# Zero-column test for the class codes moved from the Vector engine to the Scalar engine, with new code values and an earlier statistics and normalise schedule

A Trainium2 kernel in raw Bass, reviewed for correctness before it was run.

## The reference

~~~python
import numpy as np
import jax
import jax.numpy as jnp
def _softmax(x, axis=-1):
    return jax.nn.softmax(x, axis=axis)
def _gelu(x):
    return jax.nn.gelu(x, approximate=True)
def _silu(x):
    return jax.nn.silu(x)
def _sigmoid(x):
    return jax.nn.sigmoid(x)
def _layernorm(x, axis=-1, eps=1e-05):
    m = jnp.mean(x, axis=axis, keepdims=True)
    v = jnp.var(x, axis=axis, keepdims=True)
    return (x - m) / jnp.sqrt(v + eps)
def _scatter_add(tgt, idx, src, axis=0):
    return tgt.at[idx].add(src)
def _segment_sum(src, seg, n):
    return jax.ops.segment_sum(src, seg, n)
kernel_name = 'mk_adj_preln_d1_adj_r2_001c57'
def setup_inputs(seed: int=0):
    np.random.seed(seed)
    _w = jnp.asarray
    def _rec_inputs():
        import jax
        import jax.numpy as jnp
        _gk = jax.random.key(seed)
        x = 7.22e-05 + 1 * jax.random.normal(jax.random.fold_in(_gk, 1), (32, 256, 1024), jnp.float32)
        _a = jax.random.bernoulli(jax.random.fold_in(_gk, 2), 0.03125, (256, 256))
        _a = jnp.logical_or(_a, jnp.swapaxes(_a, -1, -2))
        _a = jnp.logical_or(_a, jnp.eye(256, dtype=bool))
        _af = _a.astype(jnp.float32)
        _af = _af * jax.random.uniform(jax.random.fold_in(_gk, 3), (256, 256), jnp.float32, 0.05, 0.0885215)
        adj = _af
        return (x, adj)
    x, adj = _rec_inputs()
    def _L0_gnn_setup():
        import jax, jax.numpy as jnp
        import numpy as np
        B, S, N = (8, 256, 1024)
        HID = 256
        K = 8
        def _construct_adj(x, k):
            Bn, Sn, Nn = x.shape
            fv = x.mean(axis=1)
            nf = fv / jnp.linalg.norm(fv, axis=1, keepdims=True)
            sim = nf[:, :, None] * nf[:, None, :]
            kk = min(k, Nn - 1)
            _, idx = jax.lax.top_k(sim, kk + 1)
            idx = idx[..., 1:]
            b_ix = jnp.arange(Bn)[:, None, None]
            r_ix = jnp.arange(Nn)[None, :, None]
            adj = jnp.zeros((Bn, Nn, Nn), x.dtype).at[b_ix, r_ix, idx].set(1.0)
            adj = jnp.maximum(adj, jnp.swapaxes(adj, 1, 2))
            d = jnp.arange(Nn)
            adj = adj.at[:, d, d].set(1.0)
            return adj
        def _gc(x, adj, W, b):
            deg = adj.sum(axis=2, keepdims=True)
            deg = jnp.where(deg == 0, jnp.ones_like(deg), deg)
            h = x @ W.T + b
            return jnp.einsum('bij,bjh->bih', adj / deg, h)
        key = jax.random.key(seed)
        k0, k1, k2 = jax.random.split(key, 3)
        x = jax.random.normal(k0, (B, S, N), jnp.float32)
        W1 = jax.random.normal(k1, (HID, S), jnp.float32) * 0.02
        b1 = jnp.zeros((HID,), jnp.float32)
        W2 = jax.random.normal(k2, (S, HID), jnp.float32) * 0.02
        b2 = jnp.zeros((S,), jnp.float32)
        return {'x': x, 'W1': W1, 'b1': b1, 'W2': W2, 'b2': b2}
    _L0_gnn_all = _L0_gnn_setup()
    _L0_gnn_in = {k: v for k, v in _L0_gnn_all.items() if k in ('b1', 'b2')}
    del _L0_gnn_all
    return {'x': x, 'adj': adj, 'L0_gnn_b1': _L0_gnn_in['b1'], 'L0_gnn_b2': _L0_gnn_in['b2']}
def reference(x, adj, L0_gnn_b1, L0_gnn_b2):
    import jax
    import jax.numpy as jnp
    def _L0_gnn_ref(x, W1, b1, W2, b2):
        import jax, jax.numpy as jnp
        import numpy as np
        B, S, N = (8, 256, 1024)
        HID = 256
        K = 8
        def _construct_adj(x, k):
            Bn, Sn, Nn = x.shape
            fv = x.mean(axis=1)
            nf = fv / jnp.linalg.norm(fv, axis=1, keepdims=True)
            sim = nf[:, :, None] * nf[:, None, :]
            kk = min(k, Nn - 1)
            _, idx = jax.lax.top_k(sim, kk + 1)
            idx = idx[..., 1:]
            b_ix = jnp.arange(Bn)[:, None, None]
            r_ix = jnp.arange(Nn)[None, :, None]
            adj = jnp.zeros((Bn, Nn, Nn), x.dtype).at[b_ix, r_ix, idx].set(1.0)
            adj = jnp.maximum(adj, jnp.swapaxes(adj, 1, 2))
            d = jnp.arange(Nn)
            adj = adj.at[:, d, d].set(1.0)
            return adj
        def _gc(x, adj, W, b):
            deg = adj.sum(axis=2, keepdims=True)
            deg = jnp.where(deg == 0, jnp.ones_like(deg), deg)
            h = x @ W.T + b
            return jnp.einsum('bij,bjh->bih', adj / deg, h)
        adj = _construct_adj(x, K)
        xr = jnp.swapaxes(x, 1, 2)
        h = jax.nn.relu(_gc(xr, adj, W1, b1))
        h = _gc(h, adj, W2, b2)
        return jnp.swapaxes(h, 1, 2)
    h = jnp.maximum(_layernorm(x, axis=-1), 0.0)
    x = x + _L0_gnn_ref(h, adj, L0_gnn_b1, adj, L0_gnn_b2)
    return x
_drawn_inputs = setup_inputs
def setup_inputs(seed=0):
    import zlib
    import numpy as np
    out = dict(_drawn_inputs(seed))
    spreads = {'L0_gnn_b1': (0.0, 0.341), 'L0_gnn_b2': (0.0, 0.1)}
    factors = {}
    for name, (base, spread) in spreads.items():
        noise = np.random.default_rng([zlib.crc32(name.encode()), seed]).standard_normal(out[name].shape)
        drawn = base * np.exp(spread * noise) if base else spread * noise
        out[name] = jnp.asarray(drawn.astype(out[name].dtype))
    for name, factor in factors.items():
        out[name] = (out[name] * factor).astype(out[name].dtype)
    return out
~~~

## The kernel before

This version passed the check below.

Parts that the change does not touch are left out, as marked.

~~~python
from contextlib import ExitStack
import numpy as np
import concourse.bass as bass
from concourse import mybir
F32 = mybir.dt.float32
F32R = mybir.dt.float32r
BF16 = mybir.dt.bfloat16
U32 = mybir.dt.uint32
ALU = mybir.AluOpType
ACT = mybir.ActivationFunctionType
AX_X = mybir.AxisListType.X
P = 128
KF = 2
S = KF * P
N = 1024
H = 512
G = 4
NX = 4
NR = 3
NH = 8
LEAD = 8
RB = 8
K_TOP = 8
NCLS = 8
NSRC = 9
T_MARK = -1e-30
M_MARK = -4.0
PAST = -5.0
BIG = -(2.0 ** 120)
C_COMMON, C_STATIC = 4, 6
D0 = float(K_TOP + 1)
def class_tables():
    bits = [(c & 1, 1 - (c >> 2), (c >> 1) & 1) for c in range(NCLS)]
    pick = np.array([[(1 - zc) * ms + zc * es for _, ms, es in bits] for zc, _, _ in bits], np.float32)
    adj = np.maximum(pick, pick.T)
    own = 1.0 - np.diag(adj)
    return adj, own
COLS = {}
def constants(n_groups):
    adj, own = class_tables()
    keep_own = np.diag(np.where(np.isin(np.arange(NCLS), (C_COMMON, C_STATIC)), 0.0, own))
    part = np.arange(P)
    row, quad = part % 32, part // 32
    base = np.zeros((P, n_groups))
    for k in range(n_groups):
        base[:, k] = (k * G + quad) * N + np.where((row >= 8) & (row < 16), row - 7, 0)
    parts = [
        ("cls", np.where(row < 16, row % 8, -1.0)[:, None]),
        ("less", np.where((row >= 8) & (row < 16), -1.0, 0.0)[:, None]),
        ("adj", np.tile(adj.reshape(1, -1), (P, 1))),
        ("keep_own", np.tile(keep_own.reshape(1, -1), (P, 1))),
        ("own", np.tile(own[None], (P, 1))),
        ("adj_common", np.tile(adj[None, :, C_COMMON] * D0, (P, 1))),
        ("adj_static", np.tile(adj[None, :, C_STATIC], (P, 1))),
        ("pick_n", np.array([[float(p % 32 < NCLS and (p // 32) * NCLS + p % 32 == q) for q in range(G * NCLS)]
                             for p in range(P)])),
        ("pick_k", (row[:, None] == np.arange(K_TOP)[None]).astype(np.float32)),
        ("base", base),
        ("ident", np.eye(P)),
        ("ones", np.ones((P, P))),
    ]
    at = 0
    for name, a in parts:
        COLS[name] = (at, at + a.shape[1])
        at += a.shape[1]
    small = np.concatenate([a for _, a in parts], 1).astype(np.float32)
    hidden = (row < NCLS) & (row != C_COMMON) & (row != C_STATIC)
    mask = np.where(hidden[:, None], BIG, 0.0) * np.ones((1, P))
    return small, mask.astype(np.float32)
def build(nc, x, x_t, w_t, b1, b2, small, staged, out):
    NB = x.shape[0]
    LAST = NB - 1
    GROUPS = NB // G
    S_WID = small.shape[1]
    with ExitStack() as ctx:
        def sb(name, shape, dt=F32):
            return ctx.enter_context(nc.sbuf_tensor(name, shape, dt))
        def pb(name, shape, dt=F32):
            return ctx.enter_context(nc.psum_tensor(name, shape, dt))
        def sem(name):
            return ctx.enter_context(nc.semaphore(name))
# ... lines 82 to 88 left out
        r_lo = sb("r_lo", [P, KF, N], F32R)
        fv = sb("fv", [P, N + 8])
        code = sb("code", [P, N], BF16)
        code_r = sb("code_r", [P, N], BF16)
        onehot = sb("onehot", [P, 2, 2, N], F32R)
        w = sb("w", [P, KF, S])
        w_hi = sb("w_hi", [P, KF, S], F32R)
        w_lo = sb("w_lo", [P, KF, S], F32R)
        cst = sb("cst", [P, S_WID])
        mask = sb("mask", [P, P], F32R)
        bias1 = sb("bias1", [P, KF])
        bias2 = sb("bias2", [P, KF])
        stats = sb("stats", [P, 2, KF, 2, 6])
        mv = sb("mv", [P, 2, KF, 2])
        std = sb("std", [P, KF])
        unit = sb("unit", [P, 2])
        eps = sb("eps", [P, 1])
        rstd = sb("rstd", [P, KF, RB])
        nmean = sb("nmean", [P, KF, RB])
        h_tot = sb("h_tot", [P, KF, RB])
        best = sb("best", [P, 8])
        dst = sb("dst", [P, G])
        first = sb("first", [P, 8])
        found = sb("found", [P, 8], U32)
        picked = sb("picked", [P, 8])
        node = sb("node", [P, 1])
        rows = sb("rows", [P, 1], U32)
        xg = sb("xg", [P, S])
        cnt = sb("cnt", [P, 1])
        beside = sb("beside", [P, 2])
        cnt_d = sb("cnt_d", [P, G * NCLS])
        mix = sb("mix", [P, 2, G, NCLS, NSRC])
        rdeg = sb("rdeg", [P, 2, G, NCLS])
        rdeg2 = sb("rdeg2", [P, 2, G])
# ... lines 123 to 129 left out
        ps = [pb(f"ps{u}", [P, H]) for u in range(6)]
        aux = pb("aux", [P, 2 * H])
        V2 = aux[:, 0:P]
        XT = aux[:, H:H + S].rearrange("p (k q e) -> p k q e", k=KF, q=G)
        XT0 = aux[:, H - S:H].rearrange("p (k q e) -> p k q e", k=KF, q=G)
        X1 = aux[:, H + S:H + S + KF * G * NCLS].rearrange("p (m g c) -> p m g c", m=KF, g=G)
        at = H + S + KF * G * NCLS
        DEG = aux[:, at:at + G * NCLS].rearrange("p (g c) -> p g c", g=G)
        RDS = aux[:, at + 32:at + 32 + G]
        SUMS = aux[:, at + 40:at + 40 + KF * G * 3].rearrange("p (k s g) -> p k s g", k=KF, s=3)
        PICK = aux[:, at + 64:at + 64 + K_TOP]
        STAT = aux[:, at + 72:at + 72 + K_TOP]
        ZERO = aux[:, at + 80:at + 81]
        NBC = aux[:, 2 * H - G * NCLS:2 * H]
# ... lines 144 to 224 left out
        def _(sp):
# ... lines 226 to 244 left out
            sp.dma_start(bias2[:], b2).then_inc(bias_loaded, 16)
            for b in range(NX, LEAD):
                load_x(b)
            for b in range(NR):
                load_res(b)
            for b in range(LEAD, LEAD + NX - 1):
                load_x(b)
            for t in range(NB):
                if t + LEAD + NX - 1 < NB:
                    load_x(t + LEAD + NX - 1)
                if t < LAST:
                    sp.wait_ge(out_ready, 4 * t + 4)
                    sp.dma_start(out_v[t], res[:, t % NR]).then_inc(stored[t % NR], 16)
                else:
                    for i in range(4):
                        n, m = half_of(i // 2), i % 2
                        sp.wait_ge(out_ready, 4 * t + i + 1)
                        sp.dma_start(out_v[t, :, m, n], res[:, t % NR, m, n]).then_inc(stored[t % NR], 16)
                if t + NR < NB:
                    load_res(t + NR)
            for i in range(NR):
                sp.wait_ge(stored[i], 16 * ((NB - 1 - i) // NR + 1) + (48 if i == LAST % NR else 0))
        @block.scalar
        def _(act):
            def root(b):
                act.wait_ge(stats_ready, b + 1)
                nc.scalar.activation(std[:], mv[:, b % 2, :, 1], ACT.Sqrt, bias=eps[:]).then_inc(std_ready, 1)
            def normalise(b, kf):
                a, e = b % NH, b % RB
                if kf == 0:
                    act.wait_ge(norm_ready, b + 1)
                    if b >= NH:
                        act.wait_ge(hlo_ready, nth(b - NH, 1))
                last = nc.scalar.activation(
                    hb[:, a, kf], xin[:, b % NX, kf], ACT.Relu, bias=nmean[:, kf, e:e + 1],
                    scale=rstd[:, kf, e:e + 1], accum_out=h_tot[:, kf, e:e + 1])
                if kf == KF - 1:
                    last.then_inc(h_ready, 1)
                elif b == G - 1:
                    last.then_inc(h_part, 1)
            def take_sums(k):
                act.wait_ge(fv_done, 2 * k + 1)
                if k > 0:
                    act.wait_ge(code_ready, 3 * k)
                nc.scalar.activation(fv[:, 1:H + 1], aux[:, 0:H], ACT.Copy).then_inc(fv_copied, 1)
                act.wait_ge(fv_done, 2 * k + 2)
                nc.scalar.activation(fv[:, H + 1:N], aux[:, H:N - 1], ACT.Copy).then_inc(fv_copied, 1)
                nc.scalar.activation(fv[:, 0:1], aux[:, N - 1:N], ACT.Copy).then_inc(fv_copied, 1)
            def split_h(b, h):
                n = half_of(h)
                act.wait_ge(h_ready, b + 1)
                if b > 0:
                    act.wait_ge(h_used, nth(b - 1, h))
                nc.scalar.activation(h_hi[:, :, n], hb[:, b % NH, :, n], ACT.Copy).then_inc(hhi_ready, 1)
            def relu(b, h, m):
                k, g, e = b // G, b % G, b % RB
                gp = k % 2
                bank = pair1(b, h)
                if m == 0:
                    if h == 0:
                        act.wait_ge(beta_ready, k + 1)
                    if b > 0:
                        act.wait_ge(rlo_ready, nth(b - 1, h))
                act.wait_ge(l1_done, 2 * nth(b, h) - 1 + m)
                com = dict(bias=beta[:, gp, m, g, 0:1], scale=1.0 / (D0 * D0))
                if h == 0:
                    nc.scalar.activation(r[:, m, K_TOP:H], bank[m][:, K_TOP:H], ACT.Relu,
                                         accum_out=src2[:, m, e, C_COMMON:C_COMMON + 1], **com)
                    last = nc.scalar.activation(
                        r[:, m, 0:K_TOP], bank[m][:, 0:K_TOP], ACT.Relu, bias=beta[:, gp, m, g, 1:2],
                        scale=rdeg2[:, gp, g:g + 1], accum_out=src2[:, m, e, C_STATIC:C_STATIC + 1])
                else:
                    last = nc.scalar.activation(r[:, m, H:N], bank[m][:], ACT.Relu,
                                                accum_out=src2[:, m, e, NCLS:NSRC], **com)
                last.then_inc(r_ready, 1)
            def first_unit():
                for m in range(KF):
                    relu(0, 0, m)
                    act.wait_ge(r_ready, m + 1)
                    nc.scalar.activation(r_hi[:, m, 0:H], r[:, m, 0:H], ACT.Copy).then_inc(
                        rhi_part if m == 0 else rhi_ready, 1)
            def split_r(b, h):
                n = half_of(h)
                act.wait_ge(r_ready, 2 * nth(b, h))
                if b > 0:
                    act.wait_ge(l2_done, 2 * nth(b - 1, h))
                nc.scalar.activation(r_hi[:, :, n], r[:, :, n], ACT.Copy).then_inc(rhi_ready, 1)
            act.wait_ge(unit_ready, 1)
            nc.scalar.activation(unit[:, 1:2], unit[:, 0:1], ACT.Sqrt)
            for b in range(G):
                root(b)
                normalise(b, 0)
                normalise(b, 1)
            root(4)
            split_h(0, 0)
            take_sums(0)
            split_h(0, 1)
            normalise(4, 0)
            root(5)
            normalise(4, 1)
            split_h(1, 0)
            split_h(1, 1)
            normalise(5, 0)
            normalise(5, 1)
            first_unit()
            root(6)
            relu(0, 1, 0)
            relu(0, 1, 1)
            split_r(0, 1)
            normalise(6, 0)
            normalise(6, 1)
            for t in range(LAST):
                if 0 < t < NB - LEAD:
                    normalise(t + LEAD, 0)
                    normalise(t + LEAD, 1)
                relu(t + 1, 0, 0)
                relu(t + 1, 0, 1)
                split_r(t + 1, 0)
                if t == 0:
                    root(7)
                if group_at(t, 0) is not None:
                    take_sums(group_at(t, 0))
                if t + 2 < NB:
                    split_h(t + 2, 0)
                if t == 0:
                    normalise(7, 0)
                    normalise(7, 1)
                    root(LEAD)
                if t == 1:
                    root(LEAD + 2)
                relu(t + 1, 1, 0)
                relu(t + 1, 1, 1)
                split_r(t + 1, 1)
                if t == 0:
                    take_sums(1)
                if t + 2 < NB:
                    split_h(t + 2, 1)
                if t == 0:
                    normalise(LEAD, 0)
                    normalise(LEAD, 1)
                if t == 1:
                    root(LEAD + 3)
                elif t != 2 and t + LEAD + 1 < NB:
                    root(t + LEAD + 1)
        @block.gpsimd
        def _(pool):
            def products(b):
                e, gp, g = b % RB, (b // G) % 2, b % G
                shape = [P, KF, NCLS, NSRC]
                pool.wait_ge(mix_ready, b // G + 1)
                pool.wait_ge(r_ready, 2 * nth(b, 1))
                if b > 0:
                    pool.wait_ge(src3_ready, b)
                nc.gpsimd.tensor_tensor(
                    prod[:], src2[:, :, e].unsqueeze(2).broadcast_to(shape),
                    mix[:, gp, g].unsqueeze(1).broadcast_to(shape), ALU.mult).then_inc(prod_ready, 1)
            def split_h(b, h, between=None):
                n = half_of(h)
                pool.wait_ge(hhi_ready, nth(b, h))
                for kf in range(KF):
                    if kf == 1 and between is not None:
                        products(between)
                    last = nc.gpsimd.tensor_tensor(h_lo[:, kf, n], hb[:, b % NH, kf, n], h_hi[:, kf, n].bitcast(F32),
                                                   ALU.subtract)
                last.then_inc(hlo_ready, 1)
            def split_r(b, h):
                n = half_of(h)
                for kf in range(KF):
                    if b == 0 and h == 0 and kf == 0:
                        pool.wait_ge(rhi_part, 1)
                    else:
# ... lines 416 to 426 left out
            def tables(k):
# ... lines 428 to 439 left out
                nc.gpsimd.tensor_tensor(
                    mx, mx, c_("keep_own").rearrange("p (c s) -> p c s", c=NCLS).unsqueeze(1).broadcast_to(shape),
                    ALU.add).then_inc(pool_group, 1)
                pool.wait_ge(pool_group, 4 * k + 3)
                nc.gpsimd.tensor_tensor(
# ... lines 445 to 459 left out
            for t in range(-1, LAST):
# ... lines 461 to 473 left out
                split_r(t + 1, 1)
                if t >= 0 and t + 2 < NB:
                    split_h(t + 2, 1)
                if group_at(t, 0) is not None:
                    gather(group_at(t, 0))
        @block.tensor
        def _(pe):
            def first_sums():
                for q in range(G):
                    for kf in range(KF):
                        if q == G - 1 and kf == 0:
                            pe.wait_ge(h_part, 1)
                        else:
                            pe.wait_ge(h_ready, q + 1)
                        for h in range(2):
                            last = nc.tensor.matmul(
                                aux[32 * q:32 * q + 32, half_of(h)], c_("ones")[:, 0:32], hb[:, q, kf, half_of(h)],
                                start=(kf == 0), stop=(kf == KF - 1), tile_position=(0, 32 * q))
                            if q == G - 1 and kf == KF - 1:
                                last.then_inc(fv_done, 1)
            def column_sums(k):
                pe.wait_ge(h_ready, G * k + G)
                pe.wait_ge(beta_ready, k)
                for h in range(2):
                    n = half_of(h)
                    for kf in range(KF):
                        for q in range(G):
                            last = nc.tensor.matmul(
                                aux[32 * q:32 * q + 32, n], c_("ones")[:, 0:32], hb[:, (G * k + q) % NH, kf, n],
                                start=(kf == 0), stop=(kf == KF - 1), tile_position=(0, 32 * q))
                    last.then_inc(fv_done, 1)
            def transposes(k):
                pe.wait_ge(gathered, 16 * (k + 1))
                pe.wait_ge(code_ready, 3 * k + 3)
                pe.wait_ge(fv_copied, 3 * k + 3)
                a = H if k > 0 else H - S
                for kf in range(KF):
                    last = nc.tensor.matmul(aux[:, a + kf * P:a + kf * P + P], xg[:, kf * P:kf * P + P], c_("ident"),
                                            start=True, stop=True, skip_group_check=True)
                last.then_inc(xt_done, 1)
            def spread_counts(k):
                pe.wait_ge(cntd_ready, k + 1)
                nc.tensor.matmul(NBC, c_("ones"), cnt_d[:], start=True, stop=True,
                                 skip_group_check=True).then_inc(cnt_done, 1)
            def class_values(k):
                pe.wait_ge(src1_ready, k + 1)
                for m in range(KF):
                    for kf in range(KF):
# ... lines 522 to 525 left out
            def product_hi(bank, mov, n, rest=None):
                for kf in range(KF):
                    for m in range(KF):
                        if kf == 0 and m == 1 and rest is not None:
                            pe.wait_ge(rest, 1)
                        for wt in (w_hi, w_lo):
                            nc.tensor.matmul(bank[m][:], wt[:, kf, m * P:m * P + P], mov[:, kf, n],
                                             start=(kf == 0 and wt is w_hi), stop=False, skip_group_check=True)
            def product_lo(bank, mov, n):
                for kf in range(KF):
# ... lines 536 to 539 left out
            def layer1(b, h, between=None):
                n = half_of(h)
                bank = pair1(b, h)
                pe.wait_ge(hhi_ready, nth(b, h))
                if b > 1 and h == 0:
                    pe.wait_ge(out_ready, 2 * nth(b - 2, 1))
                elif b > 0 and h == 1:
                    pe.wait_ge(out_ready, 2 * nth(b - 1, 0))
                product_hi(bank, h_hi, n)
                if between is not None:
                    between()
                pe.wait_ge(hlo_ready, nth(b, h))
                product_lo(bank, h_lo, n).then_inc(h_used, 1)
            def masks(b, h):
                pe.wait_ge(onehot_ready, 2 * (b // G) + 1 + b % G // 2)
                for m in range(KF):
                    q = rows_of(b, m)
                    nc.tensor.matmul(pair1(b, h)[m][:], mask[q, :], onehot_of(b, m, half_of(h)), start=False, stop=True,
                                     tile_position=(q.start, 0), skip_group_check=True).then_inc(l1_done, 1)
            def add_terms(b, h):
                pe.wait_ge(tab_ready, b + 1)
                for m in range(KF):
                    q = rows_of(b, m)
                    nc.tensor.matmul(pair2(b, h)[m][:], tab[q, :], onehot_of(b, m, half_of(h)), start=False, stop=True,
                                     tile_position=(q.start, 0), skip_group_check=True).then_inc(l2_done, 1)
            def layer2(b, h, between=None):
                n = half_of(h)
                bank = pair2(b, h)
                if b == 0 and h == 0:
                    pe.wait_ge(rhi_part, 1)
                    product_hi(bank, r_hi, n, rhi_ready)
                else:
                    pe.wait_ge(rhi_ready, nth(b, h))
                    product_hi(bank, r_hi, n)
                if between is not None:
                    between()
                pe.wait_ge(rlo_ready, nth(b, h))
                product_lo(bank, r_lo, n)
            def class_terms(b):
                pe.wait_ge(src3_ready, b + 1)
                k = min(b // G + 1, GROUPS - 1) if b > 0 else 0
                pe.wait_ge(fv_copied, 3 * k + 3)
                for kf in range(KF):
                    for m in range(KF):
                        q = rows_of(b, m)
                        last = nc.tensor.matmul(
                            V2[q], src3[:, kf], w[:, kf, m * P:m * P + P],
                            start=(kf == 0), stop=(kf == KF - 1), tile_position=(0, q.start), skip_group_check=True)
                last.then_inc(v2_done, 1)
            def idle_products(count, n):
                for _ in range(count):
                    nc.tensor.matmul(aux[:, 0:n], w[:, 0, 0:P], hb[:, 0, 0, 0:n], start=True, stop=True,
                                     skip_group_check=True)
            def first_counts():
                transposes(1)
                spread_counts(1)
            pe.wait_ge(small_loaded, 16)
            first_sums()
            pe.wait_ge(wlo_ready, 1)
            pe.wait_ge(w_loaded, 16)
            layer1(0, 0)
            layer1(0, 1)
            pe.wait_ge(fv_copied, 3)
            idle_products(7, H)
            spread_counts(0)
            transposes(0)
            layer1(1, 0)
            class_values(0)
            pe.wait_ge(mask_ready, 1)
            masks(0, 0)
            masks(0, 1)
            masks(1, 0)
            idle_products(2, H // 2)
            layer2(0, 0)
            for t in range(LAST):
                def terms():
                    if t > 3 and (t + 1) % G == 0:
                        class_values((t + 1) // G)
                    class_terms(t)
# ... lines 619 to 625 left out
                add_terms(t, 0)
                if group_at(t, 0) is not None:
                    column_sums(group_at(t, 0))
                layer2(t, 1)
                if group_at(t, 2) is not None:
                    transposes(group_at(t, 2))
                    spread_counts(group_at(t, 2))
# ... lines 633 to 642 left out
        def _(dve):
            def spreads(b, kf):
                a = b % NX
                if b < 2 and kf == 0:
                    dve.wait_ge(x_first[b], 16)
                else:
# ... lines 649 to 658 left out
            def moments(b):
                spreads(b, 0)
                spreads(b, 1)
                join(b)
            def scales(b):
                e = b % RB
                dve.wait_ge(std_ready, b + 1)
                nc.vector.reciprocal(rstd[:, :, e], std[:]).then_inc(dve_rstd, 1)
                dve.wait_ge(dve_rstd, b + 1)
                for kf in range(KF):
                    last = nc.vector.tensor_scalar(nmean[:, kf, e:e + 1], rstd[:, kf, e:e + 1], mv[:, b % 2, kf, 0:1], -1.0,
                                                   ALU.mult, ALU.mult)
                last.then_inc(norm_ready, 1)
            def top_first(k):
                nc.vector.memset(fv[:, N:], PAST)
                dve.wait_ge(fv_copied, 3 * k + 3)
                nc.vector.max(best[:], fv[:, 0:N]).then_inc(dve_top, 1)
                nc.vector.tensor_scalar(STAT, fv[:, 1:K_TOP + 1], 0.0, 6.0, ALU.is_equal, ALU.add)
                nc.vector.tensor_scalar(ZERO, fv[:, 0:1], 0.0, 4.0, ALU.is_equal, ALU.add).then_inc(static_ready, 1)
                nc.vector.tensor_scalar(code[:], fv[:, 0:N], 0.0, 4.0, ALU.is_equal, ALU.add).then_inc(zero_ready, 1)
            def top_next(k):
                dve.wait_ge(dve_top, 5 * k + 1)
                nc.vector.tensor_copy(first[:, 0:1], best[:, 0:1]).then_inc(dve_top, 1)
                dve.wait_ge(dve_top, 5 * k + 2)
                nc.vector.match_replace(fv[:], first[:], fv[:], T_MARK).then_inc(dve_top, 1)
            def top_best(k):
                dve.wait_ge(dve_top, 5 * k + 3)
                nc.vector.max(best[:], fv[:, 0:N]).then_inc(dve_top, 1)
            def top_rows(k):
                dve.wait_ge(dve_top, 5 * k + 4)
                nc.vector.max_index(found[:], best[:], fv[:, 0:N]).then_inc(dve_pick, 1)
                dve.wait_ge(dve_pick, 4 * k + 1)
                nc.vector.tensor_copy(PICK, found[:]).then_inc(dve_pick, 1)
                dve.wait_ge(dve_pick, 4 * k + 2)
                nc.vector.tensor_tensor(picked[:], PICK, c_("pick_k"), ALU.mult).then_inc(dve_pick, 1)
                dve.wait_ge(dve_pick, 4 * k + 3)
                nc.vector.tensor_reduce(node[:], picked[:], AX_X, ALU.add).then_inc(dve_pick, 1)
                if k > 0:
                    dve.wait_ge(gathered, 16 * k)
                dve.wait_ge(dve_pick, 4 * k + 4)
                nc.vector.tensor_scalar(rows[:], node[:], c_("base")[:, k:k + 1], None, ALU.add).then_inc(rows_ready, 1)
            def top_mark(k):
                nc.vector.match_replace(fv[:, 0:N], best[:], fv[:, 0:N], M_MARK).then_inc(dve_top, 1)
            def codes(k):
                dve.wait_ge(static_ready, k + 1)
                dve.wait_ge(zero_ready, k + 1)
                dve.wait_ge(dve_top, 5 * k + 5)
                nc.vector.scalar_tensor_tensor(code_r[:, K_TOP:N - 1], fv[:, K_TOP + 1:N], 0.0, code[:, K_TOP + 1:N],
                                               ALU.min, ALU.add).then_inc(code_ready, 1)
                nc.vector.scalar_tensor_tensor(code_r[:, 0:K_TOP], fv[:, 1:K_TOP + 1], 0.0, STAT, ALU.min,
                                               ALU.add).then_inc(code_ready, 1)
                nc.vector.scalar_tensor_tensor(code_r[:, N - 1:N], fv[:, 0:1], 0.0, ZERO, ALU.min,
                                               ALU.add).then_inc(code_ready, 1)
            def group_onehot(k):
                dve.wait_ge(code_ready, 3 * k + 3)
                nc.vector.tensor_scalar(onehot[:, k % 2, 0], code_r[:], c_("cls"), None, ALU.is_equal, ALU.add,
                                        accum_out=cnt[:]).then_inc(counted, 1)
            def group_counts(k):
                dve.wait_ge(counted, k + 1)
                nc.vector.tensor_scalar(cnt_d[:], c_("pick_n"), cnt[:], None, ALU.mult, ALU.add,
                                        accum_out=beside[:, 0:1]).then_inc(cntd_ready, 1)
            def group_twin(k, i):
                q = slice(64 * i, 64 * i + 64)
                o = slice(64 - 64 * i, 128 - 64 * i)
                nc.vector.tensor_scalar(onehot[o, k % 2, 1], code_r[q], c_("cls")[q], None, ALU.is_equal, ALU.add,
                                        accum_out=beside[o, 1:2]).then_inc(onehot_ready, 1)
            def group_degrees(k):
                gp = k % 2
# ... lines 727 to 734 left out
                dve.wait_ge(dve_deg, 4 * k + 1)
                nc.vector.tensor_reduce(DEG, mx, AX_X, ALU.add).then_inc(dve_deg, 1)
                nc.vector.tensor_copy(SUMS[:, :, 0], h_tot[:, :, e])
                dve.wait_ge(dve_deg, 4 * k + 2)
                nc.vector.tensor_tensor(DEG, DEG, c_("own").unsqueeze(1).broadcast_to([P, G, NCLS]),
                                        ALU.add).then_inc(dve_deg, 1)
                dve.wait_ge(dve_deg, 4 * k + 3)
                nc.vector.reciprocal(rdeg[:, gp], DEG).then_inc(deg_ready, 1)
# ... lines 743 to 749 left out
            def group_gathered(k):
# ... lines 751 to 757 left out
                nc.vector.tensor_tensor(hg, hg, nmean[:, :, e].unsqueeze(3).broadcast_to(shape),
                                        ALU.add).then_inc(dve_gnorm, 1)
                dve.wait_ge(dve_gnorm, 4 * k + 2)
                nc.vector.tensor_scalar(hg, hg, 0.0, None, ALU.max).then_inc(dve_gnorm, 1)
# ... lines 762 to 774 left out
            def group_biases(k):
# ... lines 776 to 780 left out
                nc.vector.tensor_tensor(
                    X1.rearrange("p m g c -> p m (g c)"), X1.rearrange("p m g c -> p m (g c)"),
                    bias1[:].unsqueeze(2).broadcast_to([P, KF, G * NCLS]), ALU.add).then_inc(dve_pre, 1)
                dve.wait_ge(dve_pre, k + 1)
                nc.vector.tensor_scalar(src2[:, :, e, 0:NCLS], X1, 0.0, None, ALU.max)
# ... lines 786 to 789 left out
            def class_terms(b):
                dve.wait_ge(prod_ready, b + 1)
                nc.vector.tensor_reduce(
                    src3[:].rearrange("p k (d c) -> p k d c", d=2),
                    prod[:].unsqueeze(2).broadcast_to([P, KF, 2, NCLS, NSRC]), AX_X, ALU.add).then_inc(src3_ready, 1)
            def table(b):
                dve.wait_ge(v2_done, b + 1)
                nc.vector.tensor_copy(v_hi[:], V2).then_inc(vhi_ready, 1)
                dve.wait_ge(vhi_ready, b + 1)
                nc.vector.scalar_tensor_tensor(tab[:], v_hi[:].bitcast(F32), c_("less"), V2,
                                               ALU.mult, ALU.add).then_inc(tab_ready, 1)
            def finish(b, h):
                n = half_of(h)
                bank = pair2(b, h)
                if h == 0:
                    dve.wait_ge(res_loaded[b % NR], 16 * (b // NR + 1))
                for m in range(KF):
                    dve.wait_ge(l2_done, 2 * nth(b, h) - 1 + m)
                    nc.vector.scalar_tensor_tensor(res[:, b % NR, m, n], bank[m][:], bias2[:, m:m + 1],
                                                   res[:, b % NR, m, n], ALU.add, ALU.add).then_inc(out_ready, 1)
            nc.vector.memset(eps[:], 1e-5)
            nc.vector.memset(unit[:, 0:1], 1.0).then_inc(unit_ready, 1)
            nc.vector.memset(first[:], PAST)
            for b in range(G):
                moments(b)
                scales(b)
            moments(4)
            spreads(5, 0)
            scales(4)
            spreads(5, 1)
            join(5)
            top_first(0)
            top_next(0)
            top_best(0)
# ... lines 824 to 828 left out
            group_counts(0)
            scales(5)
            group_degrees(0)
            group_factors(0)
# ... lines 833 to 837 left out
            spreads(7, 0)
            scales(6)
            spreads(7, 1)
            class_terms(0)
# ... lines 842 to 846 left out
            spreads(8, 1)
            scales(7)
            join(8)
            spreads(9, 0)
            spreads(9, 1)
            finish(0, 1)
            scales(8)
            join(9)
            spreads(10, 0)
# ... lines 856 to 867 left out
            finish(1, 1)
            scales(10)
            join(11)
            top_mark(1)
# ... lines 872 to 878 left out
            group_twin(1, 1)
            scales(11)
            finish(2, 1)
            group_degrees(1)
# ... lines 883 to 886 left out
            for t in range(3, NB):
                ahead = t + LEAD + 1
                if t > 3 and (t + 1) % G == 0 and t < LAST:
                    group_biases((t + 1) // G)
                table(t)
                if t == 3:
                    group_biases(1)
                finish(t, 0)
                if group_at(t, 1) is not None:
                    codes(group_at(t, 1))
                if group_at(t, 2) is not None:
                    group_counts(group_at(t, 2))
                if ahead < NB:
                    moments(ahead)
                if group_at(t, 0) is not None:
                    top_first(group_at(t, 0))
                    top_next(group_at(t, 0))
                    top_best(group_at(t, 0))
                if group_at(t, 2) is not None:
                    group_twin(group_at(t, 2), 1)
                if group_at(t, 3) is not None:
                    group_degrees(group_at(t, 3))
                    group_factors(group_at(t, 3))
                finish(t, 1)
                if group_at(t, 0) is not None:
                    top_rows(group_at(t, 0))
                if group_at(t, 1) is not None:
                    group_onehot(group_at(t, 1))
                if group_at(t, 3) is not None:
                    group_sources(group_at(t, 3))
                if t + 1 < NB:
                    class_terms(t + 1)
                if group_at(t, 0) is not None:
                    top_mark(group_at(t, 0))
                if group_at(t, 1) is not None:
                    group_twin(group_at(t, 1), 0)
                if group_at(t, 2) is not None:
                    group_gathered(group_at(t, 2))
                if ahead < NB:
                    scales(ahead)
def kernel(x, adj, L0_gnn_b1, L0_gnn_b2):
    import concourse.bacc as bacc
    from concourse.bass_utils import run_bass_kernel_spmd
    x = np.asarray(x)
    small, staged = constants(x.shape[0] // G)
    arrays = {
        "x": np.ascontiguousarray(np.roll(x, -1, axis=2)),
        "x_t": np.ascontiguousarray(x.transpose(0, 2, 1)).reshape(-1, S),
        "w_t": np.ascontiguousarray(np.asarray(adj).T),
        "b1": np.ascontiguousarray(np.asarray(L0_gnn_b1).reshape(KF, P).T),
        "b2": np.ascontiguousarray(np.asarray(L0_gnn_b2).reshape(KF, P).T),
        "small": small,
        "staged": staged,
    }
    nc = bacc.Bacc("TRN2", target_bir_lowering=False, num_devices=1)
    ins = [nc.dram_tensor(name, a.shape, F32, kind="ExternalInput").ap() for name, a in arrays.items()]
    out = nc.dram_tensor("out", arrays["x"].shape, F32, kind="ExternalOutput").ap()
    build(nc, *ins, out)
    result = run_bass_kernel_spmd(nc, [arrays], core_ids=[0])
    return np.roll(result.results[0]["out"], 1, axis=2)
~~~

## The change

The Vector engine used to build the per-column "sum is zero" codes from `fv`. The Scalar engine now builds them straight from the column sums in PSUM, as `Relu(0.5 - 2^126 * sum)`, which gives 0.5 for a zero sum and 0 otherwise. The class codes become `CODES`, so that a marked column simply adds 1 through `is_equal` against `M_MARK`. The static codes are staged in SBUF until the Scalar engine has finished with the bank. `root`, `scales` and `normalise` move earlier in each trip, so the next batch is normalised before the trip ends.

~~~diff
--- before.py
+++ after.py
@@ -34,8 +34,11 @@
     pick = np.array([[(1 - zc) * ms + zc * es for _, ms, es in bits] for zc, _, _ in bits], np.float32)
     adj = np.maximum(pick, pick.T)
     own = 1.0 - np.diag(adj)
     return adj, own
+CODES = [1.0, 1.5, 2.0, 3.0, 0.0, 0.5, 6.0, 7.0]
+HALF = 0.5
+STEEP = -(2.0 ** 126)
 COLS = {}
 def constants(n_groups):
     adj, own = class_tables()
     keep_own = np.diag(np.where(np.isin(np.arange(NCLS), (C_COMMON, C_STATIC)), 0.0, own))
@@ -44,9 +47,9 @@
     base = np.zeros((P, n_groups))
     for k in range(n_groups):
         base[:, k] = (k * G + quad) * N + np.where((row >= 8) & (row < 16), row - 7, 0)
     parts = [
-        ("cls", np.where(row < 16, row % 8, -1.0)[:, None]),
+        ("cls", np.where(row < 16, np.array(CODES)[row % 8], -1.0)[:, None]),
         ("less", np.where((row >= 8) & (row < 16), -1.0, 0.0)[:, None]),
         ("adj", np.tile(adj.reshape(1, -1), (P, 1))),
         ("keep_own", np.tile(keep_own.reshape(1, -1), (P, 1))),
         ("own", np.tile(own[None], (P, 1))),
@@ -102,12 +105,14 @@
         mv = sb("mv", [P, 2, KF, 2])
         std = sb("std", [P, KF])
         unit = sb("unit", [P, 2])
         eps = sb("eps", [P, 1])
+        half = sb("half", [P, 1])
         rstd = sb("rstd", [P, KF, RB])
         nmean = sb("nmean", [P, KF, RB])
         h_tot = sb("h_tot", [P, KF, RB])
         best = sb("best", [P, 8])
+        stat = sb("stat", [P, K_TOP])
         dst = sb("dst", [P, G])
         first = sb("first", [P, 8])
         found = sb("found", [P, 8], U32)
         picked = sb("picked", [P, 8])
@@ -289,8 +294,14 @@
                 nc.scalar.activation(fv[:, 1:H + 1], aux[:, 0:H], ACT.Copy).then_inc(fv_copied, 1)
                 act.wait_ge(fv_done, 2 * k + 2)
                 nc.scalar.activation(fv[:, H + 1:N], aux[:, H:N - 1], ACT.Copy).then_inc(fv_copied, 1)
                 nc.scalar.activation(fv[:, 0:1], aux[:, N - 1:N], ACT.Copy).then_inc(fv_copied, 1)
+            def zeros(k):
+                com = dict(bias=half[:], scale=STEEP)
+                act.wait_ge(fv_done, 2 * k + 2)
+                nc.scalar.activation(code[:, K_TOP + 1:H + 1], aux[:, K_TOP:H], ACT.Relu, **com)
+                nc.scalar.activation(code[:, H + 1:N], aux[:, H:N - 1], ACT.Relu, **com)
+                nc.scalar.activation(ZERO, aux[:, N - 1:N], ACT.Relu, **com).then_inc(zero_ready, 1)
             def split_h(b, h):
                 n = half_of(h)
                 act.wait_ge(h_ready, b + 1)
                 if b > 0:
@@ -342,8 +353,9 @@
             normalise(4, 0)
             root(5)
             normalise(4, 1)
             split_h(1, 0)
+            zeros(0)
             split_h(1, 1)
             normalise(5, 0)
             normalise(5, 1)
             first_unit()
@@ -353,11 +365,11 @@
             split_r(0, 1)
             normalise(6, 0)
             normalise(6, 1)
             for t in range(LAST):
-                if 0 < t < NB - LEAD:
-                    normalise(t + LEAD, 0)
-                    normalise(t + LEAD, 1)
+                if t == 1:
+                    normalise(LEAD + 1, 0)
+                    normalise(LEAD + 1, 1)
                 relu(t + 1, 0, 0)
                 relu(t + 1, 0, 1)
                 split_r(t + 1, 0)
                 if t == 0:
@@ -365,28 +377,35 @@
                 if group_at(t, 0) is not None:
                     take_sums(group_at(t, 0))
                 if t + 2 < NB:
                     split_h(t + 2, 0)
+                if group_at(t, 0) is not None:
+                    zeros(group_at(t, 0))
                 if t == 0:
                     normalise(7, 0)
                     normalise(7, 1)
                     root(LEAD)
                 if t == 1:
                     root(LEAD + 2)
+                if 2 < t < NB - LEAD - 1:
+                    root(t + LEAD + 1)
                 relu(t + 1, 1, 0)
                 relu(t + 1, 1, 1)
                 split_r(t + 1, 1)
                 if t == 0:
                     take_sums(1)
                 if t + 2 < NB:
                     split_h(t + 2, 1)
                 if t == 0:
+                    zeros(1)
                     normalise(LEAD, 0)
                     normalise(LEAD, 1)
+                    root(LEAD + 1)
+                elif t + LEAD + 1 < NB:
+                    normalise(t + LEAD + 1, 0)
+                    normalise(t + LEAD + 1, 1)
                 if t == 1:
                     root(LEAD + 3)
-                elif t != 2 and t + LEAD + 1 < NB:
-                    root(t + LEAD + 1)
         @block.gpsimd
         def _(pool):
             def products(b):
                 e, gp, g = b % RB, (b // G) % 2, b % G
@@ -504,9 +523,9 @@
                     last.then_inc(fv_done, 1)
             def transposes(k):
                 pe.wait_ge(gathered, 16 * (k + 1))
                 pe.wait_ge(code_ready, 3 * k + 3)
-                pe.wait_ge(fv_copied, 3 * k + 3)
+                pe.wait_ge(zero_ready, k + 1)
                 a = H if k > 0 else H - S
                 for kf in range(KF):
                     last = nc.tensor.matmul(aux[:, a + kf * P:a + kf * P + P], xg[:, kf * P:kf * P + P], c_("ident"),
                                             start=True, stop=True, skip_group_check=True)
@@ -577,9 +596,9 @@
                 product_lo(bank, r_lo, n)
             def class_terms(b):
                 pe.wait_ge(src3_ready, b + 1)
                 k = min(b // G + 1, GROUPS - 1) if b > 0 else 0
-                pe.wait_ge(fv_copied, 3 * k + 3)
+                pe.wait_ge(zero_ready, k + 1)
                 for kf in range(KF):
                     for m in range(KF):
                         q = rows_of(b, m)
                         last = nc.tensor.matmul(
@@ -598,9 +617,9 @@
             pe.wait_ge(wlo_ready, 1)
             pe.wait_ge(w_loaded, 16)
             layer1(0, 0)
             layer1(0, 1)
-            pe.wait_ge(fv_copied, 3)
+            pe.wait_ge(zero_ready, 1)
             idle_products(7, H)
             spread_counts(0)
             transposes(0)
             layer1(1, 0)
@@ -672,22 +691,24 @@
             def top_first(k):
                 nc.vector.memset(fv[:, N:], PAST)
                 dve.wait_ge(fv_copied, 3 * k + 3)
                 nc.vector.max(best[:], fv[:, 0:N]).then_inc(dve_top, 1)
-                nc.vector.tensor_scalar(STAT, fv[:, 1:K_TOP + 1], 0.0, 6.0, ALU.is_equal, ALU.add)
-                nc.vector.tensor_scalar(ZERO, fv[:, 0:1], 0.0, 4.0, ALU.is_equal, ALU.add).then_inc(static_ready, 1)
-                nc.vector.tensor_scalar(code[:], fv[:, 0:N], 0.0, 4.0, ALU.is_equal, ALU.add).then_inc(zero_ready, 1)
             def top_next(k):
                 dve.wait_ge(dve_top, 5 * k + 1)
                 nc.vector.tensor_copy(first[:, 0:1], best[:, 0:1]).then_inc(dve_top, 1)
+                nc.vector.tensor_scalar(stat[:], fv[:, 1:K_TOP + 1], 0.0, 6.0, ALU.is_equal, ALU.add,
+                                        accum_out=beside[:, 0:1]).then_inc(static_ready, 1)
                 dve.wait_ge(dve_top, 5 * k + 2)
+                dve.wait_ge(static_ready, 2 * k + 1)
                 nc.vector.match_replace(fv[:], first[:], fv[:], T_MARK).then_inc(dve_top, 1)
             def top_best(k):
                 dve.wait_ge(dve_top, 5 * k + 3)
                 nc.vector.max(best[:], fv[:, 0:N]).then_inc(dve_top, 1)
             def top_rows(k):
                 dve.wait_ge(dve_top, 5 * k + 4)
                 nc.vector.max_index(found[:], best[:], fv[:, 0:N]).then_inc(dve_pick, 1)
+                dve.wait_ge(zero_ready, k + 1)
+                nc.vector.tensor_copy(STAT, stat[:]).then_inc(static_ready, 1)
                 dve.wait_ge(dve_pick, 4 * k + 1)
                 nc.vector.tensor_copy(PICK, found[:]).then_inc(dve_pick, 1)
                 dve.wait_ge(dve_pick, 4 * k + 2)
                 nc.vector.tensor_tensor(picked[:], PICK, c_("pick_k"), ALU.mult).then_inc(dve_pick, 1)
@@ -699,16 +720,15 @@
                 nc.vector.tensor_scalar(rows[:], node[:], c_("base")[:, k:k + 1], None, ALU.add).then_inc(rows_ready, 1)
             def top_mark(k):
                 nc.vector.match_replace(fv[:, 0:N], best[:], fv[:, 0:N], M_MARK).then_inc(dve_top, 1)
             def codes(k):
-                dve.wait_ge(static_ready, k + 1)
-                dve.wait_ge(zero_ready, k + 1)
+                dve.wait_ge(static_ready, 2 * k + 2)
                 dve.wait_ge(dve_top, 5 * k + 5)
-                nc.vector.scalar_tensor_tensor(code_r[:, K_TOP:N - 1], fv[:, K_TOP + 1:N], 0.0, code[:, K_TOP + 1:N],
-                                               ALU.min, ALU.add).then_inc(code_ready, 1)
+                nc.vector.scalar_tensor_tensor(code_r[:, K_TOP:N - 1], fv[:, K_TOP + 1:N], M_MARK, code[:, K_TOP + 1:N],
+                                               ALU.is_equal, ALU.add).then_inc(code_ready, 1)
                 nc.vector.scalar_tensor_tensor(code_r[:, 0:K_TOP], fv[:, 1:K_TOP + 1], 0.0, STAT, ALU.min,
                                                ALU.add).then_inc(code_ready, 1)
-                nc.vector.scalar_tensor_tensor(code_r[:, N - 1:N], fv[:, 0:1], 0.0, ZERO, ALU.min,
+                nc.vector.scalar_tensor_tensor(code_r[:, N - 1:N], fv[:, 0:1], M_MARK, ZERO, ALU.is_equal,
                                                ALU.add).then_inc(code_ready, 1)
             def group_onehot(k):
                 dve.wait_ge(code_ready, 3 * k + 3)
                 nc.vector.tensor_scalar(onehot[:, k % 2, 0], code_r[:], c_("cls"), None, ALU.is_equal, ALU.add,
@@ -807,8 +827,9 @@
                     dve.wait_ge(l2_done, 2 * nth(b, h) - 1 + m)
                     nc.vector.scalar_tensor_tensor(res[:, b % NR, m, n], bank[m][:], bias2[:, m:m + 1],
                                                    res[:, b % NR, m, n], ALU.add, ALU.add).then_inc(out_ready, 1)
             nc.vector.memset(eps[:], 1e-5)
+            nc.vector.memset(half[:], HALF)
             nc.vector.memset(unit[:, 0:1], 1.0).then_inc(unit_ready, 1)
             nc.vector.memset(first[:], PAST)
             for b in range(G):
                 moments(b)
@@ -907,8 +928,10 @@
                 if group_at(t, 3) is not None:
                     group_degrees(group_at(t, 3))
                     group_factors(group_at(t, 3))
                 finish(t, 1)
+                if ahead < NB:
+                    scales(ahead)
                 if group_at(t, 0) is not None:
                     top_rows(group_at(t, 0))
                 if group_at(t, 1) is not None:
                     group_onehot(group_at(t, 1))
@@ -921,10 +944,8 @@
                 if group_at(t, 1) is not None:
                     group_twin(group_at(t, 1), 0)
                 if group_at(t, 2) is not None:
                     group_gathered(group_at(t, 2))
-                if ahead < NB:
-                    scales(ahead)
 def kernel(x, adj, L0_gnn_b1, L0_gnn_b2):
     import concourse.bacc as bacc
     from concourse.bass_utils import run_bass_kernel_spmd
     x = np.asarray(x)
~~~

## The check

The check is the build for the chip, then a run in the instruction-level simulator with its race detector on. The run must end, and the outputs must be finite and agree with the reference within bounds. The ways it can end:

A. it passes
B. a data race: two accesses to the same memory (SBUF, PSUM or DRAM) that nothing orders, a PSUM bank conflict among them
C. a semaphore race: a wait that different increments can meet, or an increment or clear that is not ordered with a wait and can change what the wait sees
D. deadlock or hang: instructions wait on each other for ever, whether the build finds the cycle, the simulator stops, or the run times out
E. NaN or inf turns up in an output or on the way
F. wrong values: finite, but they differ from the reference by more than the check allows
G. a read of memory that was never written or still holds another tile's data, or an access out of bounds
H. the build refuses the kernel: no space, an operand or instruction that the hardware rules do not allow, or a check of the builder such as low-precision accumulation
I. the chip stops the program with an error

## The review, before the run

**Code values.** A marked column gives 1 + 0 = 1 or 1 + 0.5 = 1.5. A common column gives 0 or 0.5. Static columns give 6 or 7, or 2 or 3 after -4. This matches `CODES` class by class, and all values are exact in bf16. `T_MARK` differs from `M_MARK`, so the removed maximum stays common.

**Columns.** `code[9:513]` comes from `aux[8:512]` (504 columns) and `code[513:1024]` from `aux[512:1023]` (511). `codes` reads exactly 9..1023, so nothing unwritten is read.

**Steep Relu.** Sums near 100 times 2^126 overflow fp32 to -inf before the Relu, which returns 0. Only the finite 0 is stored. `half` is set before the memset that raises `unit_ready`, on which the Scalar engine waits first.

**aux after `column_sums(k)`.**
- PE `class_terms`, `transposes` and the first `idle_products` now wait on `zero_ready`.
- DVE writes `STAT` and `PICK` only after `dve.wait_ge(zero_ready, k + 1)`.
- `spread_counts` follows through `cntd_ready`.
- `column_sums(k)` itself still waits on `beta_ready`.
- No other engine should be in those banks during `zeros`.

**`code` reuse.** `zeros(k+1)` follows `take_sums(k+1)`, which waits for `code_ready` 3k+3. The previous read has finished.

**Counts.** `zero_ready` rises once per group, 8 in all. The largest wait is 8, from `min(b//G+1, GROUPS-1)+1`. `static_ready` rises twice per group, and the waits are 2k+1 and 2k+2. Each semaphore is raised by one engine.

**Schedule.**
- Roots run 8, 9 (trip 0), 10, 11 (trip 1), then 12..31 (trips 3..22). Normalises run 9, 10 (trip 1), then 11..31 (trips 2..22). Each batch appears once.
- `normalise(t+9)` at the end of trip t needs `scales(t+9)`, which follows `finish(t, 1)` in all trips but trip 2. The visible waits make that depend on `split_r(t, 1)` from the previous trip, so no cycle appears.
- `root(t+9)` needs `moments(t+9)` after `finish(t, 0)`. The following `relu(t+1, 1)` already needed that finish through `layer1`.
- `zeros(0)` sits behind `split_h(1, 0)`, which needs only `layer1(0, 0)`. `zeros(1)` sits behind `split_h(2, 1)`, which needs `layer1(1, 1)`. Neither needs `top_rows` of its own group.

**Rings.** `hb` slot t+1 is guarded by `hlo_ready`, and its column sums by the Scalar engine's own `fv_done` wait. `scales(4k+6)` now precedes `group_gathered(k)`. It writes the slot of batch 4k-2, outside 4k..4k+3. `std` and `mv` reuse stays ordered.

**Least trusted place.** In `zeros`, the second activation reads `aux[:, H:N - 1]`, columns 512..1022. The third writes `ZERO`, column 832 + 80 = 912, with no wait between them. This is a read then a write on one in-order engine. The later write trails the earlier reads in a streaming pipeline. The known same-engine danger, stated in the Trainium skill's "VectorE: DVE Perf Modes", is read after write. A strict detector could still object, and `top_next` does add a wait for the comparable case on `fv`.

**Second doubt.** `stat` uses scalar 6.0 with `ALU.add` and `accum_out`. Other calls pass `None` there. If `add` served only the reduction, the +6 would be lost and the static classes would be wrong. The ordinary reading is that the element result keeps the +6 and the accumulator sums it into the unused `beside`. `beside[:, 0:1]` is shared with `group_counts`, but waits separate the two.

**Space.** The two new SBUF tensors add 36 bytes per partition.

Chances: A 0.60, B 0.17, C 0.02, D 0.04, E 0.04, F 0.08, G 0.01, H 0.03, I 0.01.

Forecast: A

## The result

The version produced NaN or inf.

~~~text
NonfiniteError: dt.float32@aux_set+8:[[1024, 128], [1, 504]]_scaled_and_biased has 64512 nonfinite elements, 100%
~~~

## The repair

A later version passed the same check. Against the failing version:

~~~diff
--- before.py
+++ after.py
@@ -31,19 +31,19 @@
 D0 = float(K_TOP + 1)
 def class_tables():
     bits = [(c & 1, 1 - (c >> 2), (c >> 1) & 1) for c in range(NCLS)]
     pick = np.array([[(1 - zc) * ms + zc * es for _, ms, es in bits] for zc, _, _ in bits], np.float32)
     adj = np.maximum(pick, pick.T)
     own = 1.0 - np.diag(adj)
     return adj, own
 CODES = [1.0, 1.5, 2.0, 3.0, 0.0, 0.5, 6.0, 7.0]
 HALF = 0.5
-STEEP = -(2.0 ** 126)
+STEEP = -(2.0 ** 112)
 COLS = {}
 def constants(n_groups):
     adj, own = class_tables()
     keep_own = np.diag(np.where(np.isin(np.arange(NCLS), (C_COMMON, C_STATIC)), 0.0, own))
     part = np.arange(P)
     row, quad = part % 32, part // 32
     base = np.zeros((P, n_groups))
     for k in range(n_groups):
         base[:, k] = (k * G + quad) * N + np.where((row >= 8) & (row < 16), row - 7, 0)
@@ -138,19 +138,19 @@
         XT = aux[:, H:H + S].rearrange("p (k q e) -> p k q e", k=KF, q=G)
         XT0 = aux[:, H - S:H].rearrange("p (k q e) -> p k q e", k=KF, q=G)
         X1 = aux[:, H + S:H + S + KF * G * NCLS].rearrange("p (m g c) -> p m g c", m=KF, g=G)
         at = H + S + KF * G * NCLS
         DEG = aux[:, at:at + G * NCLS].rearrange("p (g c) -> p g c", g=G)
         RDS = aux[:, at + 32:at + 32 + G]
         SUMS = aux[:, at + 40:at + 40 + KF * G * 3].rearrange("p (k s g) -> p k s g", k=KF, s=3)
         PICK = aux[:, at + 64:at + 64 + K_TOP]
         STAT = aux[:, at + 72:at + 72 + K_TOP]
-        ZERO = aux[:, at + 80:at + 81]
+        ZERO = aux[:, N - 1:N]
         NBC = aux[:, 2 * H - G * NCLS:2 * H]
         def c_(name):
             a, b = COLS[name]
             return cst[:, a:b]
         def rows_of(b, m):
             a = 32 * ((b % G + 2 * m) % G)
             return slice(a, a + 2 * NCLS)
         def onehot_of(b, m, n):
             return onehot[rows_of(b, m), (b // G) % 2, m, n]
@@ -291,19 +291,19 @@
                 act.wait_ge(fv_done, 2 * k + 1)
                 if k > 0:
                     act.wait_ge(code_ready, 3 * k)
                 nc.scalar.activation(fv[:, 1:H + 1], aux[:, 0:H], ACT.Copy).then_inc(fv_copied, 1)
                 act.wait_ge(fv_done, 2 * k + 2)
                 nc.scalar.activation(fv[:, H + 1:N], aux[:, H:N - 1], ACT.Copy).then_inc(fv_copied, 1)
                 nc.scalar.activation(fv[:, 0:1], aux[:, N - 1:N], ACT.Copy).then_inc(fv_copied, 1)
             def zeros(k):
                 com = dict(bias=half[:], scale=STEEP)
-                act.wait_ge(fv_done, 2 * k + 2)
+                act.wait_ge(fv_copied, 3 * k + 3)
                 nc.scalar.activation(code[:, K_TOP + 1:H + 1], aux[:, K_TOP:H], ACT.Relu, **com)
                 nc.scalar.activation(code[:, H + 1:N], aux[:, H:N - 1], ACT.Relu, **com)
                 nc.scalar.activation(ZERO, aux[:, N - 1:N], ACT.Relu, **com).then_inc(zero_ready, 1)
             def split_h(b, h):
                 n = half_of(h)
                 act.wait_ge(h_ready, b + 1)
                 if b > 0:
                     act.wait_ge(h_used, nth(b - 1, h))
                 nc.scalar.activation(h_hi[:, :, n], hb[:, b % NH, :, n], ACT.Copy).then_inc(hhi_ready, 1)
@@ -689,31 +689,31 @@
                                                    ALU.mult, ALU.mult)
                 last.then_inc(norm_ready, 1)
             def top_first(k):
                 nc.vector.memset(fv[:, N:], PAST)
                 dve.wait_ge(fv_copied, 3 * k + 3)
                 nc.vector.max(best[:], fv[:, 0:N]).then_inc(dve_top, 1)
             def top_next(k):
                 dve.wait_ge(dve_top, 5 * k + 1)
                 nc.vector.tensor_copy(first[:, 0:1], best[:, 0:1]).then_inc(dve_top, 1)
-                nc.vector.tensor_scalar(stat[:], fv[:, 1:K_TOP + 1], 0.0, 6.0, ALU.is_equal, ALU.add,
+                nc.vector.tensor_scalar(stat[:], fv[:, 1:K_TOP + 1], 0.0, None, ALU.is_equal, ALU.add,
                                         accum_out=beside[:, 0:1]).then_inc(static_ready, 1)
                 dve.wait_ge(dve_top, 5 * k + 2)
                 dve.wait_ge(static_ready, 2 * k + 1)
                 nc.vector.match_replace(fv[:], first[:], fv[:], T_MARK).then_inc(dve_top, 1)
             def top_best(k):
                 dve.wait_ge(dve_top, 5 * k + 3)
                 nc.vector.max(best[:], fv[:, 0:N]).then_inc(dve_top, 1)
             def top_rows(k):
                 dve.wait_ge(dve_top, 5 * k + 4)
                 nc.vector.max_index(found[:], best[:], fv[:, 0:N]).then_inc(dve_pick, 1)
                 dve.wait_ge(zero_ready, k + 1)
-                nc.vector.tensor_copy(STAT, stat[:]).then_inc(static_ready, 1)
+                nc.vector.tensor_scalar(STAT, stat[:], 6.0, None, ALU.add).then_inc(static_ready, 1)
                 dve.wait_ge(dve_pick, 4 * k + 1)
                 nc.vector.tensor_copy(PICK, found[:]).then_inc(dve_pick, 1)
                 dve.wait_ge(dve_pick, 4 * k + 2)
                 nc.vector.tensor_tensor(picked[:], PICK, c_("pick_k"), ALU.mult).then_inc(dve_pick, 1)
                 dve.wait_ge(dve_pick, 4 * k + 3)
                 nc.vector.tensor_reduce(node[:], picked[:], AX_X, ALU.add).then_inc(dve_pick, 1)
                 if k > 0:
                     dve.wait_ge(gathered, 16 * k)
                 dve.wait_ge(dve_pick, 4 * k + 4)
~~~

## Which parts matter

Each of these was run through the same check:

- the repair without its part at lines 300 to 300 (from `act.wait_ge(fv_done, 2 * k + 2)`) of the failing version: passed the check
- the repair without its part at lines 698 to 698 (from `nc.vector.tensor_scalar(stat[:], fv[:, 1:K_TOP + 1], 0.0, 6.0, ALU.is_`) of the failing version: passed the check
- only the part of the repair at lines 40 to 40 (from `STEEP = -(2.0 ** 126)`) of the failing version: failed with a data race ("RaceCondition: Single-core race (core 0) / WRITE(aux) without proper synchronization with prior op READ(aux) which is Activation instruction #25, but this WRITE is only synchronized with Activation instructions through #15. / Prior Instruction I-298 : ACT Activation out=[dt.bfloat16@code_set+513:[[1024, 128], [1, 511]]] in=[dt.float32@aux_set+512:[[1024, 128], [1, 511]], dt.float32@half_set:[[1, 128], [1, 1]], -5192296858534828000000000000000000, 0] func=ActivationFunctionType.Relu ")
- the repair without its part at lines 147 to 147 (from `ZERO = aux[:, at + 80:at + 81]`) of the failing version: failed with a data race ("RaceCondition: Single-core race (core 0) / WRITE(aux) without proper synchronization with prior op READ(aux) which is Activation instruction #25, but this WRITE is only synchronized with Activation instructions through #18. / Prior Instruction I-298 : ACT Activation out=[dt.bfloat16@code_set+513:[[1024, 128], [1, 511]]] in=[dt.float32@aux_set+512:[[1024, 128], [1, 511]], dt.float32@half_set:[[1, 128], [1, 1]], -5192296858534828000000000000000000, 0] func=ActivationFunctionType.Relu ")
- the repair without its part at lines 710 to 710 (from `nc.vector.tensor_copy(STAT, stat[:]).then_inc(static_ready, 1)`) of the failing version: produced NaN or inf ("NonfiniteError: rdeg has 4096 nonfinite elements, 12.5%")
- only the part of the repair at lines 147 to 147 (from `ZERO = aux[:, at + 80:at + 81]`) of the failing version: produced NaN or inf, as before

## Why

**What stopped the run.** `zeros` computes `Relu(half + STEEP * sum)` with `STEEP = -(2.0 ** 126)`. The largest fp32 value lies just below 2^128, so any column sum of 4 or more overflows to -inf once scaled.

The sums add 256 layer-normed, rectified values and come out near 100, so the product is about -2^132.7.

The tool names `aux_set+8:[[1024, 128], [1, 504]]_scaled_and_biased`. That is the input `aux[:, K_TOP:H]` of the first activation in `zeros`, and 128 × 504 = 64512, or 100%. The simulator checks the scaled and biased value, before Relu turns it into a stored 0.

**What removes it.** `STEEP = -(2.0 ** 112)` does. A layer-normed value over 1024 columns is below about 32, so a sum stays below 8192 = 2^13 and the product below 2^125. A nonzero sum above 2^-113 still gives 0. This is a cure by bound, not only a silencing. With only the `ZERO` part of the repair, the non-finite error came back as before.

**A second fault, hidden behind the first.** With only `STEEP` repaired, the run failed with a data race on `aux`. `ZERO` sat at column 832 + 80 = 912, inside `aux[:, H:N - 1]` (512..1022), which the activation just before it reads.

Counting the Scalar stream:
- The `unit` Sqrt is 1.
- The four `root`/`normalise` triples reach 13.
- `root(4)` is 14 and `split_h(0, 0)` is 15.
- `take_sums(0)` is 16 to 18.
- `split_h(0, 1)`, `normalise(4, 0)`, `root(5)`, `normalise(4, 1)` and `split_h(1, 0)` are 19 to 23.
- `zeros(0)` is 24 to 26.

So #25 is the reader the tool names, and the `ZERO` write is #26. The printed message is cut before the writer, but any writer that had waited on `zero_ready` would be ordered past #25. `ZERO = aux[:, N - 1:N]` moves the write to a column that #25 does not read. The repair without this part still raced, ordered only through #18, the last `fv_copied` copy.

**A third fault, by inference.** The repair without the `STAT` line (`tensor_copy` kept) gave non-finite `rdeg`. The repair that kept `0.0, 6.0, ALU.is_equal, ALU.add` with `accum_out`, but added 6.0 when writing `STAT`, passed. If the elements had carried the 6 already, the static codes would have been 12 or 13 (8 or 9 where marked) and matched no entry of `CODES`. So with `accum_out` the `add` seems to serve only the reduction. The failing version would then have copied codes without the 6.

**Not needed for the check.** The wait changed to `fv_copied` and the `None` in the `stat` line can each be left out. Leaving out both together was not run.

**Not settled.** Nothing shows why the check accepts the `ZERO` write at column 1023 without the `fv_copied` wait, or how the 4096 elements and 12.5% of `rdeg` come about. The third fault alone was not run.

## On a chip

Probably no harm from the overflow itself: the skill's activation-table page says an infinite scaled value takes a per-function special result, which for Relu is presumably 0 at -inf, but no value for Relu is shown. Whether the write at column 912 could overtake the earlier reads on a chip is not shown either. The missing 6 would, if the inference holds, give wrong class codes there too.

## The review in hindsight

The review named the cause and chose another letter. It wrote "Sums near 100 times 2^126 overflow fp32 to -inf before the Relu, which returns 0. Only the finite 0 is stored." It assumed that only stored values are examined, yet case E also covers an inf "on the way". The arithmetic was already done; it should have led to E, which got 0.04.

It also named the second fault exactly, the `ZERO` write at column 912 inside the 512..1022 read with no wait. Against it the review put "The later write trails the earlier reads in a streaming pipeline", an argument about hardware, while the check runs a race detector. It did add "A strict detector could still object" and gave B 0.17, its second-largest chance. That race appeared as soon as `STEEP` was repaired.

On `stat` it took "The ordinary reading is that the element result keeps the +6". The runs point the other way. The neighbouring calls were a clue: `c_("cls"), None, ALU.is_equal, ALU.add` with `accum_out` uses `add` as the reduction operator and passes no second scalar.

The overflow and the `stat` form were closed by an assumption rather than by a line of code; the write at column 912 was left as a doubt and not followed to its end.

## What to carry to other kernels

When a large scale factor is used as a step function in an activation, bound the product with the largest possible input, not only the clamped output: this check rejects an infinite scaled and biased value even if the function then discards it. When an activation writes into a buffer that the previous instruction on the same engine reads, compare the column ranges: the race detector did not accept program order alone for the write at column 912. When `accum_out` is added to a two-operator instruction, check whether the second operator still acts on the elements. A first failure can hide others, so repair every open suspicion at once.
